# A change to a kernel

A Trainium2 kernel in raw Bass for eight cores. Each change is traced through the code before it is run; then its result is given, and at the end why.

## The inputs

The reference program's inputs, by name, type and shape, before any split over the cores:

~~~text
L0_attn_u: float32 [8, 1024, 512]
L0_attn_in_w: float32 [512, 1536]
L0_attn_in_b: float32 [1536]
L0_attn_short_w: float32 [1536, 3]
L0_attn_short_b: float32 [1536]
L0_attn_mlp_w1: float32 [3, 64]
L0_attn_mlp_b1: float32 [64]
L0_attn_mlp_w2: float32 [64, 64]
L0_attn_mlp_b2: float32 [64]
L0_attn_mlp_w3: float32 [64, 64]
L0_attn_mlp_b3: float32 [64]
L0_attn_mlp_wo: float32 [64, 512]
L0_attn_freq: float32 [1, 64]
L0_attn_filt_bias: float32 [512]
L0_attn_out_w: float32 [512, 512]
L0_attn_out_b: float32 [512]
L0_ffn_router_w: float32 [16, 512]
L0_ffn_router_b: float32 [16]
L0_ffn_w1: float32 [2048, 512]
L0_ffn_b1: float32 [2048]
L0_ffn_w2: float32 [512, 2048]
L0_ffn_b2: float32 [512]
~~~

## The kernel

This version passes the check below. Parts that the changes do not touch are left out, as marked.

~~~python
from contextlib import ExitStack
import numpy as np
import concourse.bass as bass
from concourse import mybir
F32 = mybir.dt.float32
F16 = mybir.dt.float16
ALU = mybir.AluOpType
ACT = mybir.ActivationFunctionType
AX_X = mybir.AxisListType.X
P = 128
NCORES, L, D = 8, 1024, 512
NI, FILT = 3 * D, 64
KD = D // P
NG = D // P
NJ = NI // P
NT = L // P
HF = 512
NCH, NTT = L // HF, HF // P
HID, NE, TOPK = 2048, 16, 4
EPS = 1e-5
NHALF, W = 2, D // 2
GH = NG // NHALF
NPOS = 8
NPAIR = NPOS // 2
FREQ = (0, 2, 4, 6, 1, 3, 5, 7)
# ... lines 26 to 32 stand in the diff
    with ctx:
        def sb(name, offset, shape, dt):
            return nc.alloc_sbuf_tensor_at(name, shape, dt, offset=offset)
        def sem(name):
            return ctx.enter_context(nc.semaphore(name))
        def wait(eng, s, n):
            if n > 0:
                eng.wait_ge(s, n)
        K = 1024
        XS = 384
        XT = XS + 16 * K
        INW = XT + 16 * K
        R56 = INW + 24 * K
        FM = R56 + 24 * K + 64
        IM = FM + 12800
        KH = IM + 12800
        X0 = KH + 34 * K
        KS = X0 + 16 * K
# ... lines 51 to 66 left out
        x0 = sb("x0", X0, [P, NG, L], F32)
# ... lines 68 to 82 left out
        prod_even, prod_odd, prod_1 = ([sb(f"{n}_{k}", at + 4 * K * k, [P, 2, 2, W], F32) for k in range(2)]
                                       for n, at in (("prod_even", VX), ("prod_odd", VX + 8 * K), ("prod_1", X0 + 8 * K)))
        y32 = [sb(f"y32_{i}", KS + 4 * K * i, [P, 2, 2, W], F32) for i in range(2)]
        y_at = (R56, ZHL)
        yh = [sb(f"yh{h}", y_at[h], [P, NPOS, 2, W], F16) for h in range(NHALF)]
        yl = [sb(f"yl{h}", y_at[h] + 8 * K, [P, NPOS, 2, W], F16) for h in range(NHALF)]
        iv = [sb(f"iv{h}", (Z32, KS)[h], [P, NPOS, 2, GH, P], F32) for h in range(NHALF)]
        e_t = sb("e_t", XS, [P, 12, W], F32)
# ... lines 91 to 102 stand in the diff
        ht_lo = [sb(f"ht_lo{m}", X0 + 8 * K * m + 4 * K, [P, KD, HF], F16) for m in range(NCH)]
        NHB = 4
        hid_hi = [sb(f"hid_hi{i}", KS + 2 * K * i, [P, HF], F16) for i in range(NHB)]
        hid_lo = [sb(f"hid_lo{i}", KS + 2 * K * i + K, [P, HF], F16) for i in range(NHB)]
        xn2 = [sb(f"xn2_{i}", KS + 8 * K + 2 * K * i, [P, D], F32) for i in range(2)]
        relu = [sb(f"relu{i}", (KS + 12 * K, XS + 12 * K)[i], [P, HF], F32) for i in range(2)]
        rw_f = sb("rw_f", KS + 14 * K, [P, KD, NE], F32)
# ... lines 110 to 116 stand in the diff
                        ("tap_bias0", NJ), ("tap_scale1", NJ), ("tap_bias1", NJ), ("stats", NT * 6), ("meanvar", NT * 2), ("std", NT), ("rstd", NT), ("shift", NT),
                        ("newton", NT), ("stats2", NT * 6), ("meanvar2", NT * 2), ("std2", NT), ("rstd2", NT),
                        ("newton2", NT), ("eps", 1), ("sw", 1), ("lg", 64), ("top8", 32), ("above", 64),
                        ("equal", 64), ("n_above", 4), ("rank", 64), ("pick0", 64), ("pick1", 64), ("b1", NE)):
            tables[name] = sb(name, small, [P, n], F32)
            small += -(-4 * n // 32) * 32
        up = [sb(f"up{i}", (R56 + 16 * K, KH + 24 * K)[i // 2] + 4 * K * (i % 2), [P, L], F32) for i in range(4)]
        up_last = [sb(f"up_last{i}", XT + 4 * K * i, [P, L], F32) for i in range(2)]
        assert small <= 224 * K, small
        consts = tables["consts"]
        cuts = np.cumsum((0, P, NJ, 3 * NJ, NJ, 4))
        ident, in_b, short_w, short_b, mlp_v = (consts[:, i:j] for i, j in zip(cuts[:-1], cuts[1:]))
        (t1_scale, t1_bias, eps, lg, top8, above, equal, n_above, rank,
         b1) = (tables[n] for n in ("t1_scale", "t1_bias", "eps", "lg", "top8", "above", "equal", "n_above", "rank", "b1"))
        sw = tables["sw"]
        pick = [tables[f"pick{m}"] for m in range(NCH)]
        tap_scale, tap_bias = ([tables[f"tap_{n}{k}"] for k in range(2)] for n in ("scale", "bias"))
# ... lines 134 to 141 stand in the diff
        inw_in = [sem(f"inw_in{k}") for k in range(KD)]
        eps_d, pad0, tabs = sem("eps_d"), sem("pad0"), sem("tabs")
        st_d, ag_d, sd_d, rs_d, nm_d, xn_d, go = (sem(n) for n in ("st_d", "ag_d", "sd_d", "rs_d", "nm_d", "xn_d", "go"))
        xt_t, xt_h, xt_l = sem("xt_t"), sem("xt_h"), sem("xt_l")
        sw_set = sem("sw_set")
        inw_s, inw_h, inw_l = sem("inw_s"), sem("inw_h"), sem("inw_l")
        f_mm, f_dve, f_sin, k_mm, k_tap, k_fb = (sem(n) for n in ("f_mm", "f_dve", "f_sin", "k_mm", "k_tap", "k_fb"))
        up_mm, up_ev, cv_1, cv_2, vx_p, vx_t, xs_ev = (sem(n) for n in ("up_mm", "up_ev", "cv_1", "cv_2", "vx_p", "vx_t",
                                                                      "xs_ev"))
        bf_d, bf_p = sem("bf_d"), sem("bf_p")
# ... lines 152 to 171 stand in the diff
            return up[s] if s in (2, 3) else up[s % 2]
        def prod(i):
            return prod_1 if i == 1 else (prod_even, prod_odd)[i % 2]
        def up_bank(s):
            return 0 if s == NJ - 1 else 2 + 2 * (s % 2)
# ... lines 177 to 212 stand in the diff
        def tile_at(what, e):
            t, rest = divmod(e - PLAN[what], 2)
            return t if 0 <= t < NTT and not rest else None
        block = ctx.enter_context(nc.Block())
        @block.sync
        def _(sp):
            for t in range(NT):
                sp.dma_start(x_sb[:, t, :], a["x"][t * P:(t + 1) * P, :]).then_inc(x_in[t], 16)
            for k in range(KD):
                sp.dma_start(inw_f[:, k, :], a["in_w"][k * P:(k + 1) * P, :]).then_inc(inw_in[k], 16)
            sp.dma_start(decay[:, :, :], a["decay"].rearrange("(j p) c -> p j c", p=P)).then_inc(decay_in, 16)
            sp.dma_start(fwd_hi[:, :, :], a["fwd_hi"]).then_inc(fwd_in, 16)
# ... lines 225 to 257 stand in the diff
                sp.wait_ge(o_d, (m * NE + NE - 1) * NTT + t + 1)
                sp.dma_start(out[n * P:(n + 1) * P, :], xres[:, n, :]).then_inc(o_st, 16)
            sp.wait_ge(o_st, 16 * NT)
        @block.tensor
        def _(pe):
            mm = nc.tensor.matmul
            def mm3(o, s, m, start, stop):
                mm(o, s[0], m[0], start=start, stop=False)
                mm(o, s[0], m[1], start=False, stop=False)
                return mm(o, s[1], m[0], start=False, stop=stop)
            def filter_layer(n):
                if n:
                    pe.wait_ge(f_sin, n)
                for c in range(2):
                    cs = slice(FILT * c, FILT * (c + 1))
                    if n == 0:
                        last = mm(bank(6)[cs, :], fw1[:, :], zt[:, c * HF:(c + 1) * HF], start=True, stop=True)
                    else:
                        last = mm(bank(6)[cs, :], (fw2, fw3)[n - 1][cs, :], f_h[cs, :], start=True, stop=True)
                last.then_inc(f_mm, 1)
            def transpose_x(t):
# ... lines 279 to 284 left out
                for k in range(KD):
                    last = nc.tensor.transpose(bank(X_BANK[t])[:, k * P:(k + 1) * P], xn[t % 4][:, k * P:(k + 1) * P],
                                               ident[:, :])
                last.then_inc(xt_t, 1)
            def project_part(s, k, halves=range(2)):
                j, b = ORDER[s], up_bank(s)
                js = slice(j * P, (j + 1) * P)
                for c in halves:
                    cs = slice(c * HF, (c + 1) * HF)
                    last = mm3(bank(b + c), (inw_hi[:, k, js], inw_lo[:, k, js]), (xt_hi[:, k, cs], xt_lo[:, k, cs]),
# ... lines 295 to 310 left out
            def transpose_vx(h, r):
# ... lines 312 to 316 left out
                for j in range(4):
                    for g in range(GH):
                        at = pair_bank(r) * HF + j * W + g * P
                        last = nc.tensor.transpose(ps[:, at:at + P],
                                                   vx[:, GH * h + g, (4 * r + j) * P:(4 * r + j + 1) * P], ident[:, :])
                last.then_inc(vx_t, 1)
            def forward(n):
# ... lines 324 to 326 left out
                if n < 2 * NPAIR + 2:
                    wait(pe, k_ev, n - 1)
                else:
                    pe.wait_ge(pt_d, n - 2 * NPAIR - 1)
# ... lines 331 to 340 left out
                for i in range(2):
                    pos = 2 * p + i
                    for ri in range(2):
                        o = bank(pair_bank(n) + i)[:, ri * W:(ri + 1) * W]
                        for src in range(2):
                            at = ((0, 1), (2, 3))[ri][src] if pos == 0 else 1 + 3 * pos + ((0, 1), (1, 2))[ri][src]
                            last = mm3(o, (fwd_hi[:, at, :], fwd_lo[:, at, :]),
                                       (z_hi[:, pos, src, :], z_lo[:, pos, src, :]), src == 0, src == 1)
                last.then_inc(fw_mm, 1)
            def inverse(i):
                h, c, gi = i // 4, i // 2 % 2, i % 2
                pe.wait_ge(y_l, NPAIR * h + 2 * c + 2)
                pe.wait_ge(y_h, NPAIR * h + 2 * c + 2)
                wait(pe, iv_ev, i - 1)
                if i == 0:
                    pe.wait_ge(up_ev, NJ - 1)
                b = 2 + 2 * (i % 2)
                cs = slice(gi * P, (gi + 1) * P)
                for k in range(4):
# ... lines 360 to 366 stand in the diff
                last.then_inc(iv_mm, 1)
            pe.wait_ge(filt_in, 16 * 3)
            filter_layer(0)
# ... lines 370 to 414 left out
            for n in range(3 * NPAIR + 2, 4 * NPAIR):
                forward(n)
            pe.wait_ge(inv_in, 32)
            inverse(0)
            for i in range(1, 5):
                inverse(i)
# ... lines 421 to 435 stand in the diff
                n = m * NTT + t
                pe.wait_ge(xn_2, n + 1)
                if b == B_XT:
                    wait(pe, ht_h, n)
                    wait(pe, ht_l, n)
                    pe.wait_ge(x1_d, NT)
                else:
                    pe.wait_ge(x1_d, t + 1)
                for k in range(KD):
                    last = nc.tensor.transpose(bank(b)[:, k * P:(k + 1) * P], xn2[t % 2][:, k * P:(k + 1) * P],
                                               ident[:, :])
                last.then_inc(ht_t, 1)
            def route(m):
                pe.wait_ge(ht_h, (m + 1) * NTT)
                pe.wait_ge(ht_l, (m + 1) * NTT)
                for t in range(NTT):
                    ts = slice(t * P, (t + 1) * P)
                    for k in range(KD):
                        last = mm3(bank(B_RO[m])[:, t * NE:(t + 1) * NE], (ht_hi[m][:, k, ts], ht_lo[m][:, k, ts]),
                                   (rw_hi[:, k, :], rw_lo[:, k, :]), k == 0, k == KD - 1)
                last.then_inc(ro_mm, 1)
            def mlp_in(n, first=0, end=NTT):
                m, e = divmod(n, NE)
# ... lines 459 to 465 stand in the diff
                    pe.wait_ge(ht_h, m * NTT + end)
                    pe.wait_ge(ht_l, m * NTT + end)
                for k in range(KD):
                    last = mm3(bank(B_HID[n % 3])[:, ts], (w1_hi[:, k, es], w1_lo[:, k, es]),
                               (ht_hi[m][:, k, ts], ht_lo[m][:, k, ts]), k == 0, k == KD - 1)
                if end == NTT:
                    last.then_inc(f1, 1)
            def mlp_out(n):
                e = n % NE
# ... lines 475 to 481 stand in the diff
                i = n % NHB
                for t in range(NTT):
                    ts = slice(t * P, (t + 1) * P)
                    wait(pe, o_d, (n - 1) * NTT + t + 1 if n else 0)
                    mm3(bank(B_ACC + t), (hid_hi[i][:, ts], hid_lo[i][:, ts]), (w2_hi[:, e, :], w2_lo[:, e, :]),
                        True, True).then_inc(f2, 1)
            pe.wait_ge(iv_ev, 2 * NG)
            pe.wait_ge(up_ev, NJ)
# ... lines 490 to 514 stand in the diff
            out_chunk(1, range(NG - 1, NG))
            mlp_in(0, 0, 2)
            for t in range(2, NTT):
# ... lines 518 to 536 left out
        def _(act):
            fn = nc.scalar.activation
# ... lines 539 to 542 left out
            def norm_x(t):
                act.wait_ge(nm_d, t // 4 + 1)
                wait(act, xt_t, t - 3)
                fn(xn[t % 4][:, :], x_sb[:, t, :], ACT.Identity, bias=tables["shift"][:, t:t + 1],
                   scale=tables["rstd"][:, t:t + 1]).then_inc(xn_d, 1)
# ... lines 548 to 557 left out
            def evacuate(s):
                j = ORDER[s]
                src = bank(up_bank(s), 2)
                act.wait_ge(up_mm, s + 1)
                if s < NJ - 1:
                    if s >= 4:
                        act.wait_ge(cv_2, s - 3 if s < 6 else s - 1)
                    fn(up_of(s)[:, :], src, ACT.Identity, bias=in_b[:, j:j + 1], scale=1.0 / SW)
                else:
                    act.wait_ge(up_mm, NJ)
                    for k in range(2):
                        fn(up_last[k][:, :], src, ACT.Identity, bias=tap_bias[k][:, j:j + 1],
                           scale=tap_scale[k][:, j:j + 1])
                g = j % NG
                if j < NG:
                    act.wait_ge(k_tap, NT)
                    if g == NG // 2:
                        act.wait_ge(py_d, 2)
                    acc = x0[:, g, :]
                else:
                    wait(act, vx_p, g - 1)
                    acc = (acc_x1, acc_v)[j // NG - 1][g % 2][:, :]
                fn(acc, src, ACT.Identity, bias=t1_bias[:, j:j + 1], scale=t1_scale[:, j:j + 1]).then_inc(up_ev, 1)
# ... lines 581 to 586 left out
            def split_z(tr, odd):
                act.wait_ge(bf_d, ND * tr + (ND - 3 if odd else ND))
                wait(act, fw_mm, NPAIR * (tr - 1) + 2 + 2 * odd if tr else 0)
                ps_ = slice(4 * odd, 4 * odd + 4)
                fn(z_hi[:, ps_, :, :], z32[:, ps_, :, :], ACT.Copy).then_inc((z_he, z_ho)[odd], 1)
            def take_k(n):
                h, p = divmod(n, NPAIR)
                act.wait_ge(fw_mm, n + 1)
                if n == NPAIR - 1:
                    act.wait_ge(cv_2, 4)
# ... lines 597 to 599 left out
            def split_y(i):
                h, p = divmod(i, NPAIR)
                act.wait_ge(py_d, i + 1)
                if i == 0:
                    act.wait_ge(vx_p, NG)
                if h:
                    act.wait_ge(fw_mm, 3 * NPAIR + p + 1)
                fn(yh[h][:, 2 * p:2 * p + 2, :, :], y32[i % 2][:, :, :, :], ACT.Copy).then_inc(y_h, 1)
            def take_iv(i):
                h, c, gi = i // 4, i // 2 % 2, i % 2
                act.wait_ge(iv_mm, i + 1)
                if h == 0:
                    act.wait_ge(z_le, 4)
                    act.wait_ge(z_lo_, 4)
                else:
# ... lines 615 to 627 stand in the diff
                act.wait_ge(w_in[at], 16 * turn)
                fn(staged(i), staged(i), ACT.Copy, scale=SW).then_inc(w_s, 1)
                act.wait_ge(w_s, i + 1)
                fn(piece_parts(i)[0], staged(i), ACT.Copy).then_inc(w_h, 1)
# ... lines 632 to 635 left out
            act.dma_start(b1[:, :], a["b1"]).then_inc(b1_in, 16)
# ... lines 637 to 657 left out
            act.wait_ge(inw_l, KD)
# ... lines 659 to 690 left out
            evacuate(10)
            split_y(4)
            take_iv(0)
            split_y(5)
            take_iv(1)
            split_y(6)
            take_iv(2)
# ... lines 698 to 715 stand in the diff
                    .then_inc(ht_h, 1)
            def hidden(n):
                act.wait_ge(f1, n + 1)
                wait(act, h_l, n - 1)
                fn(relu[n % 2][:, :], bank(B_HID[n % 3]), ACT.Relu, bias=b1[:, n % NE:n % NE + 1]).then_inc(h_r, 1)
                act.wait_ge(h_r, n + 1)
                wait(act, f2, (n - NHB + 1) * NTT)
                fn(hid_hi[n % NHB][:, :], relu[n % 2][:, :], ACT.Copy).then_inc(h_h, 1)
            act.wait_ge(sm_in, 16 * 3)
            fn(rw_hi[:, :, :], rw_f[:, :, :], ACT.Copy, scale=SW).then_inc(rw_h, 1)
# ... lines 726 to 750 left out
        def _(dve):
            v = nc.vector
            tt, stt = v.tensor_tensor, v.scalar_tensor_tensor
# ... lines 754 to 818 left out
            def butterfly(tr, between=None):
                at = ND * tr
# ... lines 821 to 825 left out
                ends = t_m[:, 6:10, :].rearrange("p (r s) w -> p s r w", r=2)
                at_2, at_6 = FREQ.index(2), FREQ.index(6)
                f73 = slice(FREQ.index(7), FREQ.index(1), -2)
                def done(inst):
                    inst.then_inc(bf_d, 1)
# ... lines 831 to 853 left out
                A, B = t_ab[:, 0:4, :], t_ab[:, 4:8, :]
# ... lines 855 to 869 left out
            def multiply(i):
# ... lines 871 to 882 left out
                for k in range(2):
                    spec = spec_k[:, 2 * p:2 * p + 2, k:k + 1, hs].to_broadcast([P, 2, 2, W])
                    last = tt(prod(i)[k][:, :, :, :], x, spec, ALU.mult)
                    last.then_inc(pt_1, 1)
                dve.wait_ge(pt_1, 2 * i + 2)
                if p == 0:
                    last = tt(prod(i)[0][0:1, 0, 1, :], x[0:1, 0, 1, :], nyq_k[0:1, hs], ALU.mult)
# ... lines 890 to 944 left out
            v.tensor_scalar(b1[:, :], b1[:, :], SW, None, ALU.mult).then_inc(b1_s, 1)
# ... lines 946 to 967 left out
            split_y(5)
            short_conv(10)
            split_y(6)
            def gate(g):
# ... lines 972 to 1051 stand in the diff
            def norm_h(m, t):
                n = m * NTT + t
                wait(dve, ht_t, n - 1)
                v.tensor_scalar(xn2[t % 2][:, :], xres[:, n, :], mv2[:, 2 * n:2 * n + 1], rs2_t[:, n:n + 1],
                                ALU.subtract, ALU.mult).then_inc(xn_2, 1)
# ... lines 1057 to 1061 left out
            def top4(m):
                def by_tile(x):
                    return x[:, :].rearrange("p (t e) -> p t e", t=NTT)
                at = 6 * m
                dve.wait_ge(ro_mm, m + 1)
                stt(lg[:, :], bank(B_RO[m])[:, 0:NTT * NE], 1.0 / SW, rb[:, :], ALU.mult, ALU.add).then_inc(ro_ev, 1)
                dve.wait_ge(ro_ev, m + 1)
                dve.sem_inc(go, 1)
                for t in range(NTT):
                    last = v.max(top8[:, 8 * t:8 * t + 8], lg[:, t * NE:(t + 1) * NE])
                last.then_inc(tk, 1)
                dve.wait_ge(tk, at + 1)
                fourth = top8[:, :].rearrange("p (t e) -> p t e", t=NTT)[:, :, TOPK - 1:TOPK].to_broadcast([P, NTT, NE])
                tt(by_tile(above), by_tile(lg), fourth, ALU.is_gt)
                tt(by_tile(equal), by_tile(lg), fourth, ALU.is_equal).then_inc(tk, 1)
                dve.wait_ge(tk, at + 2)
                v.tensor_reduce(n_above[:, :], by_tile(above), AX_X, ALU.add)
                v.tensor_tensor_scan(rank[:, :], restart[:, :], equal[:, :], 0.0, ALU.mult, ALU.add).then_inc(tk, 1)
                dve.wait_ge(tk, at + 3)
                tt(by_tile(rank), by_tile(rank), n_above[:, :].unsqueeze(2).to_broadcast([P, NTT, NE]), ALU.add) \
                    .then_inc(tk, 1)
                dve.wait_ge(tk, at + 4)
                stt(rank[:, :], rank[:, :], float(TOPK), equal[:, :], ALU.is_le, ALU.mult).then_inc(tk, 1)
                dve.wait_ge(tk, at + 5)
                tt(above[:, :], rank[:, :], above[:, :], ALU.add).then_inc(tk, 1)
# ... lines 1087 to 1091 left out
            def add_block(n):
# ... lines 1093 to 1095 left out
                for t in range(NTT):
                    x1 = xres[:, m * NTT + t, :]
# ... lines 1098 to 1103 left out
            first, second = slice(0, 2), slice(2, NTT)
# ... lines 1105 to 1154 left out
        def _(pool):
            g_ = nc.gpsimd
            tt, stt = g_.tensor_tensor, g_.scalar_tensor_tensor
# ... lines 1158 to 1162 left out
            def butterfly(tr):
                at = NP_ * tr
                x = (ks, ks, xs, xs)[tr][:, tr % 2, :, :]
                A, B = t_ab[:, 0:4, :], t_ab[:, 4:8, :]
                def done(inst):
                    inst.then_inc(bf_p, 1)
# ... lines 1169 to 1174 left out
                wait(pool, bf_d, ND * tr)
                done(tt(A, x[:, 0:4, :], x[:, 4:8, :], ALU.add))
                done(tt(B, x[:, 0:4, :], x[:, 4:8, :], ALU.subtract))
                pool.wait_ge(bf_p, at + 1)
                wait(pool, z_le, tr)
                done(tt(t_c[:, :, :], A[:, 0:2, :], A[:, 2:4, :], ALU.add))
                done(tt(z32[:, FREQ.index(4), :, :], A[:, 0:2, :], A[:, 2:4, :], ALU.subtract))
                pool.wait_ge(bf_p, at + 4)
# ... lines 1183 to 1186 left out
            def last_conv():
                acc = x0[:, NG - 1, :]
                pool.wait_ge(up_ev, NJ)
                tt(acc[:, 1:], acc[:, 1:], up_last[0][:, 0:L - 1], ALU.add).then_inc(cv_1, 1)
                pool.wait_ge(cv_1, NJ)
                tt(acc[:, 2:], acc[:, 2:], up_last[1][:, 0:L - 2], ALU.add).then_inc(cv_2, 1)
            def split_z(tr):
                pool.wait_ge(z_ho, tr + 1)
                wait(pool, fw_mm, NPAIR * tr if tr else 0)
                tt(z_lo[:, 4:8, :, :], z32[:, 4:8, :, :], z_hi[:, 4:8, :, :], ALU.subtract).then_inc(z_lo_, 1)
            def combine(i):
                kr, ki = prod(i)
                pool.wait_ge(pt_d, i + 1)
                if i == 0:
                    pool.wait_ge(bf_d, 3 * ND)
                wait(pool, y_l, i - 1)
# ... lines 1203 to 1237 stand in the diff
                tt(inw_f[:, k, :], inw_f[:, k, :], sw[:, :].to_broadcast([P, NI]), ALU.mult).then_inc(inw_s, 1)
            def split_inw(k):
                pool.wait_ge(inw_h, k + 1)
                tt(inw_lo[:, k, :], inw_f[:, k, :], inw_hi[:, k, :], ALU.subtract).then_inc(inw_l, 1)
            for k in range(KD - 1):
# ... lines 1243 to 1257 left out
            butterfly(3)
            combine(0)
            combine(1)
# ... lines 1261 to 1282 stand in the diff
            split_w(EARLY_W)
            for n in range(NTT):
                add_b2(n)
            for i in range(EARLY_W + 1, READY_W):
                split_w(i)
            for e in range(NE):
                if READY_W + e < NW:
                    split_w(READY_W + e)
# ... lines 1291 to 1294 left out
def layouts(x):
# ... lines 1296 to 1300 left out
    return {
        "zt_w1": np.concatenate([position_features(), x["L0_attn_mlp_w1"]], axis=1),
        "in_w": x["L0_attn_in_w"],
        "filt_b": x["L0_attn_filt_bias"].reshape(1, D),
        "consts": np.concatenate([np.eye(P, dtype=np.float32), cols(x["L0_attn_in_b"], NJ),
                                  x["L0_attn_short_w"].reshape(NJ, P, 3).transpose(1, 0, 2).reshape(P, 3 * NJ),
# ... lines 1307 to 1313 stand in the diff
        "b1": cols(x["L0_ffn_b1"], NE),
        "w2t": x["L0_ffn_w2"].T,
        "b2": x["L0_ffn_b2"],
# ... lines 1317 to 1320 left out
def transform_matrices():
    q = np.arange(P)
    fwd, inv = [], []
    p = np.arange(P // 2)
    a0 = 2 * np.pi * np.outer(q, 16 * p) / 2048
    a8 = 2 * np.pi * np.outer(q, 8 + 16 * p) / 2048
    none = np.zeros((P, P // 2))
    s0 = -np.sin(a0)
    s0[:, 0] = np.cos(np.pi * q)
    fwd += [np.hstack([np.cos(a0), none]), np.hstack([none, np.cos(a8)]), np.hstack([s0, none]),
            np.hstack([none, -np.sin(a8)])]
# ... lines 1332 to 1344 stand in the diff
    t = np.linspace(0.0, 1.0, L, dtype=f)
    w = (f(2.0 * np.pi) * np.linspace(0.0, L - 1.0, L, dtype=f) / f(L)).astype(f)
    angle = f(0.0001) * w
    return np.stack([t, np.cos(angle), -np.sin(angle)]).astype(f)
def constants():
    f = np.float32
    t = np.linspace(0.0, 1.0, L, dtype=f)
    deltas = np.linspace(np.log(0.01) / 1.5, np.log(0.01) / 0.3, D, dtype=f)
    decay = np.exp(-t[:, None] * np.abs(deltas)[None, :])
    fwd, inv = (parts(m) for m in transform_matrices())
# ... lines 1355 to 1372 left out
~~~

## The check

Each version is built for the chip and then run in the instruction-level simulator with its race detector on. The run must end, and the outputs must be finite and agree with the reference within bounds. A version can fail by a data race, a semaphore race, a deadlock, NaN or inf, wrong values, a read of memory that it has not written, or a refusal by the build. The simulator fills memory that was never written with NaN and refuses most reads of bytes that still belong to an earlier tile. The race detector takes semaphore waits and drains, with what follows from them, as order. Queue order serves between TensorE's matmuls and transposes, except in the row-tile case below; on another engine it does not order a compute instruction's write after an earlier compute instruction's read, whatever the distance. It also counts as data races, when nothing orders them, two engines on one PSUM bank and 32-partition quadrant, reads included; two matmuls from different row tiles of one tiling mode into one bank and quadrant; and two Pool instructions in which different Q7 cores both read or both write the same 16 partitions, the cores being counted from each operand's start partition. A wait on an engine's compute instruction covers its earlier compute instructions. Most reads of SBUF or PSUM bytes last written under another tensor's name are refused, padding included.

## Change 1, to the kernel above

~~~diff
--- before.py
+++ after.py
@@ -26,7 +26,7 @@
 NMAT = 4 + 3 * (NPOS - 1)
 C1, C2, C3 = (float(np.cos(np.pi * k / 8)) for k in (1, 2, 3))
 TAN = C3 / C1
-SW, SK, SV, SY = 64.0, 64.0, 64.0, 64.0
+SW, SK, SV = 64.0, 64.0, 64.0
 ORDER = (8, 4, 9, 5, 10, 6, 11, 7, 0, 1, 2, 3)
 def build(nc, a, out):
     ctx = ExitStack()
@@ -91,12 +91,11 @@
         o_t = sb("o_t", VX, [P, 16, W], F32)
         yconv = sb("yconv", R56 + 8 * K, [P, NT, GH, P], F32)
         g_at = (FM, XT)
-        g_hi = [sb(f"g_hi{h}", g_at[h], [P, GH, L], F16) for h in range(NHALF)]
-        g_lo = [sb(f"g_lo{h}", g_at[h] + 4 * K, [P, GH, L], F16) for h in range(NHALF)]
+        gated = [sb(f"gated{h}", g_at[h], [P, GH, L], F32) for h in range(NHALF)]
         wst = [sb(f"wst{i}", at, [P, 1024], F32) for i, at in enumerate(
-            (XT + 8 * K, XT + 12 * K, FM + 8 * K, IM + 4 * K, KH + 8 * K, KH + 12 * K))]
+            (XT + 8 * K, XT + 12 * K, FM + 8 * K, IM + 4 * K))]
         w1_hi, w1_lo = (sb(n, INW + 16 * K * i, [P, KD, HID], F16) for i, n in enumerate(("w1_hi", "w1_lo")))
-        ow_hi, ow_lo = (sb(n, R56 + 16 * K + 4 * K * i, [P, KD, D], F16) for i, n in enumerate(("ow_hi", "ow_lo")))
+        ow = sb("ow", R56 + 16 * K, [P, KD, D], F32)
         w2_hi, w2_lo = (sb(n, KH + 16 * K * i, [P, NE, D], F16) for i, n in enumerate(("w2_hi", "w2_lo")))
         xres = sb("xres", ZHL, [P, NT, D], F32)
         ht_hi = [sb(f"ht_hi{m}", X0 + 8 * K * m, [P, KD, HF], F16) for m in range(NCH)]
@@ -110,7 +109,9 @@
         rw_hi, rw_lo = (sb(n, KS + 14 * K + 256 + 128 * i, [P, KD, NE], F16) for i, n in enumerate(("rw_hi", "rw_lo")))
         rb = sb("rb", KS + 14 * K + 512, [P, NTT * NE], F32)
         restart = sb("restart", KS + 14 * K + 768, [P, NTT * NE], F32)
-        out_b, b2 = (sb(n, IM + 2 * K * i, [P, D], F32) for i, n in enumerate(("out_b", "b2")))
+        b2 = sb("b2", IM + 2 * K, [P, D], F32)
+        out_b = sb("out_b", IM, [1, D], F32)
+        ones = sb("ones", XS + 12 * K + 2 * K, [1, P], F32)
         small = END
         tables = {}
         for name, n in (("consts", P + 5 * NJ + 4), ("t1_scale", NJ), ("t1_bias", NJ), ("tap_scale0", NJ),
@@ -134,8 +135,7 @@
         ps = ctx.enter_context(nc.psum_tensor("ps", [P, 8 * HF], F32))
         def bank(i, n=1):
             return ps[:, i * HF:(i + n) * HF]
-        OW_N, NST = 2, 4
-        NW = OW_N + NE
+        NST, NW = 4, NE
         x_in = [sem(f"x_in{t}") for t in range(NT)]
         const_in, filt_in, decay_in, fwd_in, inv_in = (sem(n) for n in ("const_in", "filt_in", "decay_in", "fwd_in",
                                                                       "inv_in"))
@@ -152,20 +152,20 @@
         z_he, z_ho, z_le, z_lo_ = (sem(n) for n in ("z_he", "z_ho", "z_le", "z_lo_"))
         fw_mm, k_ev, kn_d = sem("fw_mm"), sem("k_ev"), sem("kn_d")
         pt_1, pt_d, py_d, y_h, y_l = (sem(n) for n in ("pt_1", "pt_d", "py_d", "y_h", "y_l"))
-        iv_mm, iv_ev, ib_d, ib_p = (sem(n) for n in ("iv_mm", "iv_ev", "ib_d", "ib_p"))
-        g_d, g_h, g_l = sem("g_d"), sem("g_h"), sem("g_l")
-        w_in = [sem(f"w_in{i}") for i in range(NST + OW_N)]
+        iv_mm, iv_ev, ib_d = (sem(n) for n in ("iv_mm", "iv_ev", "ib_d"))
+        g_d = sem("g_d")
+        w_in = [sem(f"w_in{i}") for i in range(NST)]
+        ow_in, one_set = sem("ow_in"), sem("one_set")
         w_h, w_l = sem("w_h"), sem("w_l")
         b1_in, b1_s, sm_in, rw_h, rw_l, w_s = (sem(n) for n in ("b1_in", "b1_s", "sm_in", "rw_h", "rw_l", "w_s"))
         xr_in = [sem(f"xr_in{t}") for t in range(NT)]
-        ob_in, xr_b, xr_b2 = sem("ob_in"), sem("xr_b"), sem("xr_b2")
+        ob_in, b2_in, xr_b2 = sem("ob_in"), sem("b2_in"), sem("xr_b2")
         op_mm, x1_d, st2, ag2, sd2, rs2, xn_2 = (sem(n) for n in ("op_mm", "x1_d", "st2", "ag2", "sd2", "rs2", "xn_2"))
         ht_t, ht_h, ht_l = sem("ht_t"), sem("ht_h"), sem("ht_l")
         ro_mm, ro_ev, tk, pk_d = (sem(n) for n in ("ro_mm", "ro_ev", "tk", "pk_d"))
         f1, f2, h_r, h_h, h_l, o_d, o_st = (sem(n) for n in ("f1", "f2", "h_r", "h_h", "h_l", "o_d", "o_st"))
         ND, NP_ = 13, 8
-        NDI, NPI = 21, 9
-        ODD_SUMS = (0, 2, 4, 6, 8, 12)
+        NDI = 21
         X_BANK = (0, 1, 2, 3, 0, 1, 7, 6)
         TAP_BANK = X_BANK[4:]
         def up_of(s):
@@ -177,36 +177,29 @@
         def pair_bank(n):
             return (0, 6)[n % 2]
         def piece_parts(i):
-            if i < OW_N:
-                return [w[:, 2 * i:2 * i + 2, :] for w in (ow_hi, ow_lo)]
-            e, second = divmod(i - OW_N, 2)
+            e, second = divmod(i, 2)
             if second:
                 return [w[:, 2 * e:2 * e + 2, :] for w in (w2_hi, w2_lo)]
             return [w[:, :, 2 * e * P:(2 * e + 2) * P] for w in (w1_hi, w1_lo)]
         def piece_source(i):
-            if i < OW_N:
-                return a["out_w"][2 * i * P:(2 * i + 2) * P, :].rearrange("(k p) n -> p k n", p=P)
-            e, second = divmod(i - OW_N, 2)
+            e, second = divmod(i, 2)
             if second:
                 return a["w2t"][2 * e * P:(2 * e + 2) * P, :].rearrange("(e p) n -> p e n", p=P)
             return a["w1t"][:, 2 * e * P:(2 * e + 2) * P].rearrange("(k p) n -> p k n", p=P)
         def place(i):
-            return (NST + i, 1) if i < OW_N else ((i - OW_N) % NST, (i - OW_N) // NST + 1)
+            return i % NST, i // NST + 1
         def staged(i):
-            k = KD if i >= OW_N and (i - OW_N) % 2 == 0 else 2
-            return wst[place(i)[0]][:, :].rearrange("p (k n) -> p k n", k=k)
+            return wst[place(i)[0]][:, :].rearrange("p (k n) -> p k n", k=2 if i % 2 else KD)
         def wait_piece_room(eng, i):
             if i == 0:
-                eng.wait_ge(cv_2, NJ - 1)
-            if i == OW_N:
                 eng.wait_ge(up_mm, NJ)
                 eng.wait_ge(iv_mm, 2 * GH)
-            if i == OW_N + 1:
+            if i == 1:
                 eng.wait_ge(pt_d, NHALF * NPAIR)
         PLAN = dict(norm=2, transpose=3)
         ROUTE_AT, TOP_AT = 11, 11
         NB, AHEAD = NCH * NE, 2
-        EARLY_W = OW_N + 3
+        EARLY_W = 3
         READY_W = EARLY_W + 2
         B_RO, B_XT, B_HID, B_ACC = (7, 2), 2, (0, 1, 3), 4
         OP_BANK, FIRST_XT = (0, 1, 6, 7, 4, 5, 2, 3), (0, 1, 6, 7)
@@ -225,33 +218,32 @@
             sp.dma_start(fwd_lo[:, :, :], a["fwd_lo"]).then_inc(fwd_in, 16)
             def load_piece(i):
                 if i == 0:
-                    sp.wait_ge(pt_d, NPAIR + 2)
-                if i == OW_N:
                     sp.wait_ge(up_mm, NJ)
-                if i == OW_N + 2:
+                if i == 2:
                     sp.wait_ge(fw_mm, 4 * NPAIR)
-                if i == OW_N + 3:
+                if i == 3:
                     sp.wait_ge(iv_mm, 2 * NG)
-                if i >= OW_N + NST:
+                if i >= NST:
                     sp.wait_ge(w_l, i - NST + 1)
                 sp.dma_start(staged(i), piece_source(i)).then_inc(w_in[place(i)[0]], 16)
             sp.wait_ge(bf_d, 4 * ND)
             sp.dma_start(inv_hi[:, :, :], a["inv_hi"]).then_inc(inv_in, 16)
             sp.dma_start(inv_lo[:, :, :], a["inv_lo"]).then_inc(inv_in, 16)
-            for i in range(OW_N + 3):
+            sp.wait_ge(cv_2, NJ - 1)
+            sp.dma_start(ow[:, :, :], a["out_w"].rearrange("(k p) n -> p k n", p=P)).then_inc(ow_in, 16)
+            for i in range(3):
                 load_piece(i)
             sp.wait_ge(iv_mm, 2 * NG)
+            sp.dma_start(out_b[:, :], a["out_b"]).then_inc(ob_in, 16)
             for t in range(NT):
                 sp.dma_start(xres[:, t, :], a["x"][t * P:(t + 1) * P, :]).then_inc(xr_in[t], 16)
-            for dst, name in ((out_b, "out_b"), (b2, "b2")):
-                sp.dma_start(dst[:, :], a[name].partition_broadcast(P)).then_inc(ob_in, 16)
-            load_piece(OW_N + 3)
+            sp.dma_start(b2[:, :], a["b2"].partition_broadcast(P)).then_inc(b2_in, 16)
+            load_piece(3)
             sp.wait_ge(ib_d, 2 * NDI)
-            sp.wait_ge(ib_p, 2 * NPI)
             sp.dma_start(rw_f[:, :, :], a["rwt"].rearrange("(k p) n -> p k n", p=P)).then_inc(sm_in, 16)
             sp.dma_start(rb[:, :], a["rb"].partition_broadcast(P)).then_inc(sm_in, 16)
             sp.dma_start(restart[:, :], a["restart"].partition_broadcast(P)).then_inc(sm_in, 16)
-            for i in range(OW_N + NST, NW):
+            for i in range(NST, NW):
                 load_piece(i)
             for n in range(NT):
                 m, t = divmod(n, NTT)
@@ -360,7 +352,7 @@
                     pos = 4 * c + k
                     o = ps[:, b * HF + k * 2 * P:b * HF + (k + 1) * 2 * P]
                     for src in range(2):
-                        at = 2 * src if pos == 0 else 1 + 3 * pos + 1 - src
+                        at = 2 * src if pos == 0 else 1 + 3 * pos + src
                         last = mm3(o, (yh[h][:, pos, src, cs], yl[h][:, pos, src, cs]),
                                    [v[:, at:at + 2, :].rearrange("p a n -> p (a n)") for v in (inv_hi, inv_lo)],
                                    src == 0, src == 1)
@@ -421,15 +413,11 @@
             project(NJ - 1)
             for i in range(5, 8):
                 inverse(i)
-            def out_high(n, g):
+            def out_bias(n):
+                mm(bank(OP_BANK[n]), ones[:, :], out_b[:, :], start=True, stop=False)
+            def out_part(n, g):
                 h, gi = divmod(g, GH)
-                high = g_hi[h][:, gi, n * P:(n + 1) * P]
-                mm(bank(OP_BANK[n]), high, ow_hi[:, g, :], start=g == 0, stop=False)
-                mm(bank(OP_BANK[n]), high, ow_lo[:, g, :], start=False, stop=False)
-            def out_low(n, g):
-                h, gi = divmod(g, GH)
-                last = mm(bank(OP_BANK[n]), g_lo[h][:, gi, n * P:(n + 1) * P], ow_hi[:, g, :],
-                          start=False, stop=g == NG - 1)
+                last = mm(bank(OP_BANK[n]), gated[h][:, gi, n * P:(n + 1) * P], ow[:, g, :], start=False, stop=g == NG - 1)
                 if g == NG - 1:
                     last.then_inc(op_mm, 1)
             def transpose_h(m, t, b):
@@ -459,7 +447,7 @@
                 es, ts = slice(e * P, (e + 1) * P), slice(first * P, end * P)
                 wait(pe, h_r, n - 2)
                 if m == 0 and e % 2 == 0:
-                    pe.wait_ge(w_l, OW_N + e + 1)
+                    pe.wait_ge(w_l, e + 1)
                     if e == 2:
                         pe.wait_ge(x1_d, NT)
                 if n in (0, NE):
@@ -475,7 +463,7 @@
                 pe.wait_ge(h_h, n + 1)
                 pe.wait_ge(h_l, n + 1)
                 if n < NE and e % 2 == 0:
-                    pe.wait_ge(w_l, OW_N + e + 2)
+                    pe.wait_ge(w_l, e + 2)
                 if n == 0:
                     pe.wait_ge(x1_d, NT)
                     pe.wait_ge(ro_ev, 1)
@@ -490,25 +478,25 @@
             pe.wait_ge(pt_d, 2 * NPAIR)
             def out_chunk(m, groups):
                 for g in groups:
-                    pe.wait_ge(w_l, g // GH + 1)
-                    pe.wait_ge(g_h, g + 1)
-                    pe.wait_ge(g_l, g + 1)
+                    pe.wait_ge(g_d, g + 1)
                     for n in range(m * NTT, (m + 1) * NTT):
-                        out_high(n, g)
-                        out_low(n, g)
+                        out_part(n, g)
+            pe.wait_ge(ob_in, 16)
+            pe.wait_ge(one_set, 1)
+            pe.wait_ge(ow_in, 16)
+            for n in range(NTT):
+                out_bias(n)
             out_chunk(0, range(GH))
-            pe.wait_ge(ib_d, 2 * NDI - 8)
+            pe.wait_ge(ib_d, NDI + 8)
+            for n in range(NTT, NT):
+                out_bias(n)
             out_chunk(1, range(GH))
-            pe.wait_ge(w_l, OW_N)
-            pe.wait_ge(g_h, NG - 1)
             for n in range(NTT):
-                out_high(n, NG - 2)
-            pe.wait_ge(g_h, NG)
-            pe.wait_ge(g_l, NG)
+                pe.wait_ge(g_d, NG - 1)
+                out_part(n, NG - 2)
             for n in range(NTT):
-                out_low(n, NG - 2)
-                out_high(n, NG - 1)
-                out_low(n, NG - 1)
+                pe.wait_ge(g_d, NG)
+                out_part(n, NG - 1)
             out_chunk(1, range(GH, NG - 1))
             for t in range(2):
                 transpose_h(0, t, FIRST_XT[t])
@@ -615,13 +603,6 @@
                     act.wait_ge(y_l, 2 * NPAIR)
                 fn(iv[h][:, 4 * c:4 * c + 4, :, gi, :], bank(2 + 2 * (i % 2), 2).rearrange("p (f k q) -> p f k q", f=4, k=2),
                    ACT.Copy).then_inc(iv_ev, 1)
-            def split_g(g):
-                h, gi = divmod(g, GH)
-                act.wait_ge(g_d, g + 1)
-                act.wait_ge(fw_mm, 4 * NPAIR)
-                if h:
-                    act.wait_ge(cv_2, NJ)
-                fn(g_hi[h][:, gi, :].rearrange("p (j q) -> p j q", j=NT), yconv[:, :, gi, :], ACT.Copy).then_inc(g_h, 1)
             def split_w(i):
                 wait_piece_room(act, i)
                 at, turn = place(i)
@@ -698,18 +679,11 @@
             take_iv(3)
             split_y(7)
             take_iv(4)
-            for i in range(OW_N):
+            evacuate(11)
+            for i in range(5, 8):
+                take_iv(i)
+            for i in range(EARLY_W):
                 split_w(i)
-            evacuate(11)
-            for i in range(5, 7):
-                take_iv(i)
-            split_g(0)
-            take_iv(7)
-            split_g(1)
-            for i in range(OW_N, EARLY_W):
-                split_w(i)
-            split_g(2)
-            split_g(3)
             def split_h(m, t, b):
                 act.wait_ge(ht_t, m * NTT + t + 1)
                 fn(ht_hi[m][:, :, t * P:(t + 1) * P], bank(b).rearrange("p (k t) -> p k t", k=KD), ACT.Copy) \
@@ -972,80 +946,74 @@
                 h, gi = divmod(g, GH)
                 dve.wait_ge(ib_d, NDI * (h + 1))
                 dve.wait_ge(cv_2, NJ - NG + g + 1)
-                y = yconv[:, :, gi, :]
-                stt(y, y, SY / L, x0[:, g, :].rearrange("p (j q) -> p j q", j=NT), ALU.mult, ALU.mult).then_inc(g_d, 1)
-            def split_g(g):
-                h, gi = divmod(g, GH)
-                dve.wait_ge(g_h, g + 1)
-                g_parts = [v[h][:, gi, :].rearrange("p (j q) -> p j q", j=NT) for v in (g_lo, g_hi)]
-                tt(g_parts[0], yconv[:, :, gi, :], g_parts[1], ALU.subtract) \
-                    .then_inc(g_l, 1)
+                if g == 0:
+                    dve.wait_ge(fw_mm, 4 * NPAIR)
+                stt(gated[h][:, gi, :].rearrange("p (j q) -> p j q", j=NT), yconv[:, :, gi, :], 1.0 / L,
+                    x0[:, g, :].rearrange("p (j q) -> p j q", j=NT), ALU.mult, ALU.mult).then_inc(g_d, 1)
             def inverse_butterfly(h):
-                at, base = NDI * h, NPI * h
-                x = iv[h][:, :, :, :, :].rearrange("p f k g q -> p f k (g q)")
-                def z(f, ri):
-                    return x[:, FREQ.index(f), ri, :]
+                at = NDI * h
+                x = iv[h][:, :, :, :, :].rearrange("p f k g q -> p (f k) (g q)")
                 def y(j):
                     return yconv[:, j, :, :].rearrange("p j g q -> p j (g q)")
-                def e(n):
-                    return e_t[:, n, :]
-                def o(n):
-                    return o_t[:, n, :]
                 def done(inst):
                     inst.then_inc(ib_d, 1)
-                C_, D_, PV, UQ, W1_, W3_, E0 = 0, 1, 2, 4, 6, 7, 8
-                S17, D17, S35, D35, A, B = ODD_SUMS
-                d17s35, d35s17 = slice(D17, S35 + 2, 3), slice(D35, S17, -5)
+                def after(n):
+                    dve.wait_ge(ib_d, at + n)
+                s2, d2, s2v_d2u, d2v_up = (e_t[:, s, :] for s in (slice(0, 2), slice(2, 4), slice(1, 3), slice(5, 2, -2)))
+                base, near, far, mid = e_t[:, 4:6, :], e_t[:, 6:8, :], e_t[:, 8:10, :], e_t[:, 10:12, :]
+                both = e_t[:, 6:10, :]
+                s_odd, d_odd, turns, ab = (o_t[:, s, :] for s in (slice(0, 4), slice(4, 8), slice(8, 12), slice(0, 4)))
+                u17v17, u35v35, d35_s17, d17_s35 = (o_t[:, s, :] for s in (
+                    slice(0, 6, 5), slice(2, 8, 5), slice(6, 0, -5), slice(4, 2, -1)))
+                sums, diffs, across, ends = (o_t[:, s, :] for s in (
+                    slice(12, 14), slice(14, 16), slice(13, 15), slice(12, 16, 3)))
+                f2, f6 = x[:, 2:4, :], x[:, 6:8, :]
+                f13 = x[:, 8:12, :].rearrange("p (f k) w -> p f (k w)", k=2)
+                f75 = x[:, 12:16, :].rearrange("p (f k) w -> p f (k w)", k=2)[:, ::-1, :]
                 dve.wait_ge(iv_ev, 4 * (h + 1))
                 if h == 0:
                     dve.wait_ge(bf_p, 4 * NP_)
-                done(tt(e(C_), z(0, 0), z(0, 1), ALU.add))
-                done(tt(e(D_), z(0, 0), z(0, 1), ALU.subtract))
-                if h == 0:
+                    dve.wait_ge(py_d, 2 * NPAIR)
                     split_y(2 * NPAIR - 1)
-                else:
-                    split_g(GH * h - 1)
-                done(tt(e(slice(PV, PV + 2)), x[:, FREQ.index(2), :, :], x[:, FREQ.index(6), :, :], ALU.add))
-                done(tt(e(slice(UQ, UQ + 2)), x[:, FREQ.index(2), :, :], x[:, FREQ.index(6), :, :], ALU.subtract))
-                dve.wait_ge(ib_d, at + 4)
-                done(tt(e(slice(E0, E0 + 4, 3)), e(slice(C_, C_ + 2)), x[:, FREQ.index(4), :, :], ALU.add))
-                done(tt(e(slice(E0 + 1, E0 + 3)), e(slice(C_, C_ + 2)), x[:, FREQ.index(4), :, :], ALU.subtract))
-                done(tt(e(W1_), e(UQ), e(PV + 1), ALU.subtract))
-                done(tt(e(W3_), e(UQ), e(PV + 1), ALU.add))
-                dve.wait_ge(ib_p, base + 4)
-                done(stt(o(slice(A + 1, B + 1, 3)), o(d35s17), TAN, o(d17s35), ALU.mult, ALU.add))
-                done(stt(o(slice(A + 3, B + 3, 3)), o(d17s35), -TAN, o(d35s17), ALU.mult, ALU.add))
-                dve.wait_ge(ib_d, at + 8)
-                wait(dve, g_l, GH * h)
-                wait(dve, g_h, GH * h)
-                done(tt(y(slice(0, 7, 6)), e(slice(E0, E0 + 2)), e(slice(PV, UQ + 2, 3)), ALU.add))
-                done(tt(y(slice(4, 1, -2)), e(slice(E0, E0 + 2)), e(slice(PV, UQ + 2, 3)), ALU.subtract))
-                done(stt(y(slice(1, 8, 6)), e(slice(W1_, W1_ + 2)), C2, e(slice(E0 + 2, E0 + 4)), ALU.mult, ALU.add))
-                done(stt(y(slice(5, 2, -2)), e(slice(W1_, W1_ + 2)), -C2, e(slice(E0 + 2, E0 + 4)), ALU.mult, ALU.add))
-                dve.wait_ge(ib_d, at + 10)
-                dve.wait_ge(ib_p, base + NPI - 1)
-                done(tt(o(slice(3, 6)), o(slice(A + 1, A + 4)), o(slice(B, B + 3)), ALU.add))
-                dve.wait_ge(ib_d, at + 15)
-                dve.wait_ge(ib_p, base + NPI)
-                one = [slice(n, n + 1) for n in range(16)]
-                done(tt(y(one[0]), y(one[0]), o(one[A]), ALU.add))
-                done(tt(y(one[4]), y(one[4]), o(one[B + 3]), ALU.subtract))
-                for j, n, c in ((slice(1, 6, 4), slice(0, 3, 2), C1), (slice(3, 8, 4), slice(5, 2, -2), -C1),
-                                (one[2], one[1], C2), (one[6], one[4], -C2)):
-                    done(stt(y(j), o(n), c, y(j), ALU.mult, ALU.add))
+                done(tt(s2, f2, f6, ALU.add))
+                done(tt(d2, f2, f6, ALU.subtract))
+                done(tt(s_odd.rearrange("p (f k) w -> p f (k w)", k=2), f13, f75, ALU.add))
+                done(tt(d_odd.rearrange("p (f k) w -> p f (k w)", k=2), f13, f75, ALU.subtract))
+                done(tt(base[:, 0, :], x[:, 0, :], x[:, 4, :], ALU.add))
+                done(tt(base[:, 1, :], x[:, 0, :], x[:, 4, :], ALU.subtract))
+                after(2)
+                done(stt(near, s2v_d2u, C2, x[:, 5:0:-4, :], ALU.mult, ALU.add))
+                done(stt(far, s2v_d2u, -C2, x[:, 5:0:-4, :], ALU.mult, ALU.add))
+                after(4)
+                done(tt(sums, u17v17, u35v35, ALU.add))
+                done(tt(diffs, u17v17, u35v35, ALU.subtract))
+                done(stt(turns[:, 0:2, :], d35_s17, TAN, d17_s35, ALU.mult, ALU.add))
+                done(stt(turns[:, 2:4, :], d17_s35, -TAN, d35_s17, ALU.mult, ALU.add))
+                wait(dve, g_d, GH * h)
+                done(tt(y(slice(0, 1)), base[:, 0:1, :], s2[:, 0:1, :], ALU.add))
+                done(tt(y(slice(4, 5)), base[:, 0:1, :], s2[:, 0:1, :], ALU.subtract))
+                after(12)
+                done(stt(ab, turns, C1, both, ALU.mult, ALU.add))
+                done(stt(mid, across, C2, d2v_up, ALU.mult, ALU.add))
+                after(14)
+                done(tt(y(slice(0, 5, 4)), y(slice(0, 5, 4)), ends, ALU.add))
+                after(15)
+                done(tt(y(slice(1, 6, 4)), ab[:, 1:4:2, :], ab[:, 0:3:2, :], ALU.add))
+                done(tt(y(slice(7, 2, -4)), ab[:, 1:4:2, :], ab[:, 0:3:2, :], ALU.subtract))
+                after(16)
+                done(tt(y(slice(2, 3)), mid[:, 0:1, :], mid[:, 1:2, :], ALU.add))
+                done(tt(y(slice(6, 7)), mid[:, 0:1, :], mid[:, 1:2, :], ALU.subtract))
             for h in range(NHALF):
                 inverse_butterfly(h)
                 for g in range(GH * h, GH * h + GH):
                     gate(g)
-                for g in range(GH * h, GH * h + GH if h else GH - 1):
-                    split_g(g)
             st2_t, mv2, sd2_t, rs2_t, nw2 = (tables[n] for n in ("stats2", "meanvar2", "std2", "rstd2", "newton2"))
             def residual(m, t, b):
                 n = m * NTT + t
                 x1 = xres[:, n, :]
                 dve.wait_ge(op_mm, n + 1)
-                dve.wait_ge(xr_b, n + 1)
-                stt(x1, bank(b), 1.0 / (SY * SW), x1, ALU.mult, ALU.add).then_inc(x1_d, 1)
+                dve.wait_ge(xr_in[n], 16)
+                tt(x1, bank(b), x1, ALU.add).then_inc(x1_d, 1)
             def stats_h(n):
                 dve.wait_ge(x1_d, n + 1)
                 v.bn_stats(st2_t[:, 6 * n:6 * n + 6], xres[:, n, :]).then_inc(st2, 1)
@@ -1203,35 +1171,12 @@
                 y = y32[i % 2]
                 tt(y[:, :, 0, :], kr[:, :, 0, :], ki[:, :, 1, :], ALU.subtract)
                 tt(y[:, :, 1, :], kr[:, :, 1, :], ki[:, :, 0, :], ALU.add).then_inc(py_d, 1)
-            def odd_inverse(h):
-                at = NPI * h
-                x = iv[h][:, :, :, :, :].rearrange("p f k g q -> p f k (g q)")
-                S17, D17, S35, D35, A, B = ODD_SUMS
-                def o(n):
-                    return o_t[:, n, :]
-                def done(inst):
-                    inst.then_inc(ib_p, 1)
-                pool.wait_ge(iv_ev, 4 * (h + 1))
-                if h:
-                    pool.wait_ge(ib_d, NDI * h)
-                f1_, f3_, f5_, f7_ = (x[:, FREQ.index(f), :, :] for f in (1, 3, 5, 7))
-                done(tt(o_t[:, S17:S17 + 2, :], f1_, f7_, ALU.add))
-                done(tt(o_t[:, D17:D17 + 2, :], f1_, f7_, ALU.subtract))
-                done(tt(o_t[:, S35:S35 + 2, :], f3_, f5_, ALU.add))
-                done(tt(o_t[:, D35:D35 + 2, :], f3_, f5_, ALU.subtract))
-                pool.wait_ge(ib_p, at + 4)
-                done(tt(o(A), o(S17), o(S35), ALU.add))
-                done(tt(o(A + 2), o(S17), o(S35), ALU.subtract))
-                done(tt(o(B + 1), o(D17 + 1), o(D35 + 1), ALU.add))
-                done(tt(o(B + 3), o(D17 + 1), o(D35 + 1), ALU.subtract))
-                pool.wait_ge(ib_p, at + NPI - 1)
-                pool.wait_ge(ib_d, NDI * h + 10)
-                done(tt(o(slice(0, 3)), o(slice(A + 1, A + 4)), o(slice(B, B + 3)), ALU.subtract))
             def split_w(i):
                 pool.wait_ge(w_h, i + 1)
                 hi, lo = piece_parts(i)
                 tt(lo, staged(i), hi, ALU.subtract).then_inc(w_l, 1)
             g_.memset(sw[:, :], SW).then_inc(sw_set, 1)
+            g_.memset(ones[:, :], 1.0).then_inc(one_set, 1)
             pool.wait_ge(sw_set, 1)
             def scale_inw(k):
                 pool.wait_ge(inw_in[k], 16)
@@ -1261,22 +1206,10 @@
             split_z(3)
             for i in range(2, 2 * NPAIR):
                 combine(i)
-            odd_inverse(0)
-            split_w(0)
             last_conv()
-            odd_inverse(1)
-            for i in range(1, OW_N):
+            for i in range(EARLY_W):
                 split_w(i)
-            def add_out_b(n):
-                pool.wait_ge(xr_in[n], 16)
-                tt(xres[:, n, :], xres[:, n, :], out_b[:, :], ALU.add).then_inc(xr_b, 1)
-            pool.wait_ge(ob_in, 32)
-            for n in range(NTT):
-                add_out_b(n)
-            for i in range(OW_N, EARLY_W):
-                split_w(i)
-            for n in range(NTT, NT):
-                add_out_b(n)
+            pool.wait_ge(b2_in, 16)
             def add_b2(n):
                 pool.wait_ge(xn_2, n + 1)
                 tt(xres[:, n, :], xres[:, n, :], b2[:, :], ALU.add).then_inc(xr_b2, 1)
@@ -1307,7 +1240,7 @@
                                   cols(x["L0_attn_short_b"], NJ), np.concatenate([mlp_v, mlp_v])], axis=1),
         "fw": np.concatenate([fw, fw]),
         "out_w": x["L0_attn_out_w"],
-        "out_b": x["L0_attn_out_b"],
+        "out_b": x["L0_attn_out_b"].reshape(1, D),
         "rwt": x["L0_ffn_router_w"].T,
         "rb": np.concatenate([x["L0_ffn_router_b"]] * NTT),
         "w1t": x["L0_ffn_w1"].T,
@@ -1332,13 +1265,13 @@
     c0, n0 = np.cos(a0).T.copy(), -np.sin(a0).T
     c0[0] *= 0.5
     n0[0] = 0.5 * np.cos(np.pi * q)
-    none = none.T
-    inv += [np.vstack([c0, none]), np.vstack([none, np.cos(a8).T]), np.vstack([n0, none]), np.vstack([none, -np.sin(a8).T])]
+    c8, n8 = np.cos(a8).T, -np.sin(a8).T
+    inv += [np.vstack([c0, c8]), np.vstack([c0, -c8]), np.vstack([n0, n8]), np.vstack([n0, -n8])]
     for f in FREQ[1:]:
         ang = 2 * np.pi * np.outer(q, f + 16 * np.arange(P)) / 2048
         c, s = np.cos(ang), np.sin(ang)
         fwd += [c, -s, -c]
-        inv += [-s.T, c.T, s.T]
+        inv += [c.T, -s.T, -c.T]
     return [np.stack(m, axis=1) for m in (fwd, inv)]
 def position_features():
     f = np.float32
~~~

### Trace

1. Hunks in order:
 - `SY` goes; `gated0` (FM) and `gated1` (XT), F32 8 KiB each, replace `g_hi`/`g_lo`; `wst` drops to four; `ow` is F32 at R56+16K.
 - `out_b` is [1, D] at IM, `b2` stays at IM+2K; new `ones` at XS+14K.
 - Semaphores `ib_p`, `g_h`, `g_l`, `xr_b` go; `ow_in`, `one_set`, `b2_in` come; `NDI` stays 21.
 - Weight pieces are renumbered with no `OW_N`; the SP loads change.
 - `inverse` index and inverse matrices change.
 - PE gets `out_bias` and `out_part`; the `out_chunk` waits are replaced.
 - ACT loses `split_g`. DVE gets a new `inverse_butterfly`, and `gate` writes `gated` directly.
 - Pool loses `odd_inverse` and `add_out_b`, gains the `ones` memset; `last_conv` now follows `combine`.

2. `inverse_butterfly` counts. The `done` calls run: s2, d2 (2); s_odd, d_odd (4); base (6); near, far (8); sums, diffs, turns (12); y0, y4 (14); ab (15); mid (16); ends (17); y1/y5, y7/y3 (19); y2, y6 (21). The total equals `NDI = 21`. Each reader: near and far need s2, d2, closed by `after(2)`; sums and turns need slots 0 to 7, closed by `after(4)`; ab overwrites `o_t` 0:4, which steps 9 to 12 read, closed by `after(12)`; ends needs y0, y4, closed by `after(14)`; y1/y5 need ab, by `after(15)`; y2 needs mid, by `after(16)`. mid reads `e_t` slots 5 and 3, written by counts 6 and 2, before `after(12)`.

3. Does half 1 overwrite `e_t` while half 0 still reads it? Between them stand gate(0) and gate(1), whose `dve.wait_ge(ib_d, NDI * (h + 1))` is 21 for h=0. All of half 0 has finished by then. `yconv` is rewritten by half 1 only after `wait(dve, g_d, GH * h)`, that is g_d ≥ 2.

4. `ow`: 4 × 512 × 4 B = 8 KiB at R56+16K, the bytes of `up[0]` and `up[1]`. The load waits `sp.wait_ge(cv_2, NJ - 1)` = 11, so the first 11 convolutions are complete; the twelfth uses `up_last` instead. `yconv` spans R56+8K to R56+16K and does not touch it. The load is safe against `up`.

5. `out_b` at IM is written after `sp.wait_ge(iv_mm, 2 * NG)` = 8, the last reader of the inverse matrices; `wst3` starts at IM+4K and `b2` at IM+2K, so there is no overlap. PE waits `ob_in` 16. `gated0` spans FM to FM+8K, and gate(0) waits `fw_mm` 16, the last reader of the forward matrices. `wst2` starts at FM+8K. These are clear.

6. `gated1`, at XT, [P, 2, 1024] F32: gi=0 is XT to XT+4K, gi=1 is XT+4K to XT+8K. Another tenant is `up_last{i}` at `XT + 4 * K * i`, so `up_last[0]` is exactly gated1's gi=0 plane and `up_last[1]` its gi=1 plane. Who reads them, and is that over before gate(2) and gate(3)?
 - The reader is Pool's `last_conv`: `pool.wait_ge(up_ev, NJ)`, then `tt(acc[:, 1:], ..., up_last[0][:, 0:L - 1])` incrementing `cv_1`, then `up_last[1]`, incrementing `cv_2` to 12.
 - The writer is DVE's gate: `dve.wait_ge(cv_2, NJ - NG + g + 1)`. For g=0: 9; g=1: 10; g=2: 11; g=3: 12.
 - gate(2) waits for 11 only. The first 11 increments come from convolutions other than `last_conv`, which is the twelfth (its own `cv_1` wait is for NJ = 12). So 11 can be met with `last_conv` unstarted.

7. Does another wait order gate(2) after Pool's read of `up_last[0]`? The waits DVE meets before it in the printed code: pt_1, iv_ev 4 and 8, bf_p 32, py_d 8, ib_d, g_d, cv_2 9 and 10, fw_mm 16. bf_p and py_d come from Pool instructions before `last_conv`. iv_ev 8 comes from ACT, whose `evacuate(11)` precedes `take_iv(5)`: this orders the writing of `up_last` by ACT, not the reading by Pool. The ACT waits printed between, iv_mm and y_l, do not involve `last_conv`.

8. The waits removed with the old blocks: the old ACT `split_g` had `if h: act.wait_ge(cv_2, NJ)` before writing the XT planes, and old DVE waited `ib_p` from `odd_inverse(1)`, which Pool issued after `last_conv`. Both are gone, and gate(2) has nothing in their place. The write by DVE of XT..XT+4K and the read by Pool of the same bytes are unordered: a write-after-read race on SBUF. For gate(3), 12 covers `last_conv` fully.

9. `ones` at XS+14K to XS+14K+512 on partition 0. `relu1` ends at XS+14K, so it does not overlap. The memset stands near the start of Pool's program, while PE reads it in `out_bias` much later. Who else uses XS..XT, 16 KiB, in between? `x_sb` needs 8 × 512 × 4 B = 16 KiB, and `xs`, indexed `[:, tr % 2, 0:8, W]`, needs 2 × 8 × 256 × 4 B = 16 KiB too if F32. Their definitions are left out. If `x_sb` sits at XS, the tile-7 load, issued by SP without a wait, races with the memset. If only `xs` does, its later write leaves the `ones` bytes under another name and the matmul's read is refused. The printed lines do not decide it.

10. PSUM for the bias matmuls: chunk 0 uses banks 0, 1, 6, 7 after `iv_ev` 8 and `up_ev` 12; chunk 1 uses 4, 5, 2, 3 after `ib_d` 29, which follows DVE's wait for `iv_ev` 8. `start=True` in `out_bias` opens one group per bank, followed by `out_part` with `start=False`; the Trainium skill's PSUM page says the opening matmul clears the bank's bits, which suits one group per bank. `residual` waits `op_mm` and `xr_in`. No fault here.

11. Weighing. The XT race follows wholly from printed lines and does not depend on how fast the engines run, since no chain of waits joins `last_conv` to gate(2). The `ones` placement may add an even earlier race at the x load, or a refused read shortly before gate(2); that refused read is the only rival seen. The forecast is a data race.

Verdict before the run: it fails with a data race (chance of passing: 4 in 100).

### Result

The version failed with a data race.

~~~text
RaceCondition: Single-core race (core 0)
WRITE(x_sb_43) without proper synchronization with prior op WRITE(ones_133) which is Pool instruction #6, but this WRITE is only synchronized with Pool instructions through #4. The current op is SDMA packets on HWDGE queue of SP (qSPDynamicHW) engines 0,1,2,3,4,5,6,7,8,9,10,11,12,13,14,15 (#7 on engine 0).
Prior Instruction I-4135 :  PL Memset out=[dt.float32@ones_133_set:[[128, 1], [1, 128]]] mode=Const constant=1065353216  update:S[one_set]++1
Current Instruction I-179 :  SP DMACopy out=[dt.float32@x_sb_43_set+3584:[[4096, 128], [1, 512]]] in=[dt.float32@in_x_set+458752:[[512, 128], [1, 512]]] queue=qSPDynamicHW mode=Copy oob_is_err=True cce_op=AluOpType.bypass single_packet=False ant_dge_precooked=True  update:S[x_in7]+=16
~~~

## Trying a fix

Step 9 left this open and the run settles it. `x_sb_43_set+3584` is seven tiles of 512 elements, byte 14336, so `x_sb` starts at `XS` and tile 7 covers `ones` at XS+14K. SP's load (`x_in7`) does not wait for Pool's Memset (`one_set`): the load is ordered after Pool #4 only, the memset is #6. The new line `ones = sb(...)` together with the early `g_.memset(ones[:, :], 1.0)` set it off. Waiting for the memset before the load would not do, because the load then overwrites the ones. The memset has to follow every early tenant of those bytes, `x_sb` among them. `iv_mm` at `2 * NG` supplies that: the last inverse products depend on all products, transforms and normalised tiles before them. The later printed tenants, `e_t` and `relu1`, end at or below XS+14K. Step 8's race remains too: gate(2) writes `gated1` over `up_last[0]` on count 11. Both gates of the second half must wait for `NJ`.

~~~diff
--- before.py
+++ after.py
@@ -946,5 +946,5 @@
                 h, gi = divmod(g, GH)
                 dve.wait_ge(ib_d, NDI * (h + 1))
-                dve.wait_ge(cv_2, NJ - NG + g + 1)
+                dve.wait_ge(cv_2, NJ if h else NJ - NG + g + 1)
                 if g == 0:
                     dve.wait_ge(fw_mm, 4 * NPAIR)
@@ -1177,5 +1177,4 @@
                 tt(lo, staged(i), hi, ALU.subtract).then_inc(w_l, 1)
             g_.memset(sw[:, :], SW).then_inc(sw_set, 1)
-            g_.memset(ones[:, :], 1.0).then_inc(one_set, 1)
             pool.wait_ge(sw_set, 1)
             def scale_inw(k):
@@ -1208,4 +1207,6 @@
                 combine(i)
             last_conv()
+            pool.wait_ge(iv_mm, 2 * NG)
+            g_.memset(ones[:, :], 1.0).then_inc(one_set, 1)
             for i in range(EARLY_W):
                 split_w(i)
~~~

The memset now follows the last inverse matmul, and PE reads `ones` only after `one_set`. No cycle arises: the inverses need nothing that Pool issues after `last_conv`. Gates 2 and 3 both follow Pool's reads of `up_last`. The butterfly counts still total 21, and its signs agree with the new matrices when recomputed. What remains is a tenant in a left-out line, or another fault hidden by the early stop, such as one around the piece loads. Passing is likely. Chance of passing: 80 in 100.

The patched version failed with a data race.

~~~text
RaceCondition: Single-core race (core 0)
READ(e_t_95) without proper synchronization with prior op WRITE(e_t_95) which is DVE instruction #187, but this READ is only synchronized with DVE instructions through #186.
Prior Instruction I-3460 : DVE TensorTensor out=[dt.float32@e_t_95_set+1024:[[3072, 128], [1, 256]]] in=[dt.float32@iv0_93_set:[[4096, 128], [1, 256]], dt.float32@iv0_93_set+1024:[[4096, 128], [1, 256]]] op=AluOpType.add  update:S[ib_d]++1
Current Instruction I-3470 : DVE TensorTensor out=[dt.float32@yconv_97_set:[[2048, 128], [1, 256]]] in=[dt.float32@e_t_95_set+1024:[[3072, 128], [1, 256]], dt.float32@e_t_95_set:[[3072, 128], [1, 256]]] op=AluOpType.add  update:S[ib_d]++1
~~~

### A second try, on top of the first

The first fault is gone: the run passes the `x_sb` load and reaches DVE's inverse butterfly, where a fault that it hid now shows. Step 2 checks that y0 and y4 come before `ends`, but not what they read. The prior instruction, #187, adds `iv0` rows 0 and 4 into `e_t+1024`, slot 4: that is `base[:, 0, :]`, count 5 of `ib_d`. The current one is y0, which reads slots 4 and 0 into `yconv`. The last `ib_d` wait before it is `after(4)`, so #186, count 4, is the last covered. The change wrote both lines. Queue order on DVE does not order this read, so y0 and y4 need a wait for count 5 in front of them. Raising `after(4)` would serve too, but would hold back sums and turns, which need only counts 3 and 4. Recounted, `mid`, `ab`, `ends` and the final y's have their sources covered.

~~~diff
--- before.py
+++ after.py
@@ -991,4 +991,5 @@
                 done(stt(turns[:, 2:4, :], d17_s35, -TAN, d35_s17, ALU.mult, ALU.add))
                 wait(dve, g_d, GH * h)
+                after(5)
                 done(tt(y(slice(0, 1)), base[:, 0:1, :], s2[:, 0:1, :], ALU.add))
                 done(tt(y(slice(4, 5)), base[:, 0:1, :], s2[:, 0:1, :], ALU.subtract))
~~~

Count 5 is issued eight instructions before y0 on the same queue, so the wait always ends and adds no count: `NDI` stays 21. It serves both halves, since `after` adds `at`. `base[:, 1, :]`, count 6, is read only by `near`'s successor `mid`, behind `after(12)`. The later waits 14, 15 and 16 match their producers. The remaining risk is a fault further on, in the gates, the output product or the piece loads, which the run has not yet reached. Chance of passing: 84 in 100.

The patched version passed the check.

The run confirms that the first patch and `after(5)` together satisfy the check; the patched version was not run on a chip. Where `xs` lies is not printed, so that the wait on `iv_mm` clears its uses too rests on left-out lines; the pass agrees with it. The gate hunk was never tested alone. The patch cures the reported faults. Pool gives up the early memset; its wait holds back no weight split, since `split_w(0)` needs `w_h`, which ACT signals after `take_iv(7)`. A slot of its own among `tables` is another place for `ones`, if the space allows.

## Why change 1 failed

Two writers of the same bytes need an order, and the order has to leave each value in place until its last read; the first half comes from the message and the stated check. Before the change no `ones` existed: Pool added a broadcast `out_b` to `xres`, so there was no early memset in the bytes that the load of tile 7 writes.

The second fault falls under another rule: a DVE instruction that reads what an earlier one wrote needs a wait that covers the writer, or an explicit drain. The old butterfly had `dve.wait_ge(ib_d, at + 8)` before its first `yconv` output, which covered all of its `e_t` sources.

A chip would be harmed by the first fault. The 512 B on partition 0 hold either `x_sb[0, 7, 0:128]` or 1.0. If the memset lands after the load and before the norm reads tile 7, that part of x is spoiled. If the load lands last, the 1.0 values are lost, and `out_bias` multiplies `out_b` by whatever those bytes hold by then.

For the second fault no harm on a chip is shown. The Trainium skill's page on VectorE perf modes reports stale reads between two consecutive DVE instructions without a semaphore, and says that one intervening DVE instruction removes them; here seven stand between count 5 and y0. The check, however, takes no distance on the queue as order, and `after(5)` supplies the order.

The trace in hindsight. The forecast was right, but the trace ranked another cause first. Steps 6 to 8 decided it with the XT overlap; the reported race was only an open doubt in step 9, which rested on left-out definitions. The message settles that doubt.

Step 2 is false: "Each reader:" leaves out `y(slice(0, 1))` and `y(slice(4, 5))`, counts 13 and 14. Both read count 5 behind only `after(4)`. The second run reported this race for the first of them, and with `after(5)` the patched version passes.

The XT race of steps 6 to 8 stands by the code, but no run reported it: the first try already mended it, and gate(2) in the patched version waits for `NJ`.

To carry over. When a change puts a small constant into an existing scratch region and fills it early, list every tenant of those bytes from the first DMA to the last read. When a butterfly is reordered, recount each operand's producer against the latest `after(n)`.
